# A change to a kernel

A Trainium2 kernel in raw Bass. Each change is traced through the code before it is run; then its result is given, and at the end why.

## The inputs

From the reference program:

~~~python
kernel_name = 'mk_xattn_ffn_d2_seqx_r4_8ab025'
~~~

The reference program's inputs, by name, type and shape:

~~~text
x: float32 [32, 112, 256]
ctx_1024: float32 [32, 375, 256]
L0_xattn_Wq: float32 [256, 1024]
L0_xattn_Wk: float32 [256, 1024]
L0_xattn_Wv: float32 [256, 1024]
L0_xattn_Wo: float32 [1024, 256]
L0_xattn_bo: float32 [256]
L0_ffn_w1: float32 [1024, 256]
L0_ffn_conv_w: float32 [1024, 1, 3]
L0_ffn_conv_b: float32 [1024]
L0_ffn_w2: float32 [256, 1024]
L1_xattn_Wq: float32 [256, 256]
L1_xattn_Wk: float32 [256, 256]
L1_xattn_Wv: float32 [256, 256]
L1_xattn_Wo: float32 [256, 256]
L1_xattn_q_norm_w: float32 [16]
L1_xattn_k_norm_w: float32 [16]
L1_ffn_w1: float32 [1024, 256]
L1_ffn_b1: float32 [1024]
L1_ffn_w2: float32 [256, 1024]
L1_ffn_b2: float32 [256]
~~~

## The kernel

This version passes the check below. Parts that the changes do not touch are left out, as marked.

~~~python
from contextlib import ExitStack
import numpy as np
import concourse.bass as bass
from concourse import mybir
F32 = mybir.dt.float32
F32R = mybir.dt.float32r
BF16 = mybir.dt.bfloat16
ALU = mybir.AluOpType
ACT = mybir.ActivationFunctionType
AX_X = mybir.AxisListType.X
P = 128
ROUND = 12582912.0
WHOLE = 8388608.0
LN_EPS = 1e-5
RMS_EPS = 1e-6
# ... lines 16 to 19 left out
class Steps:
# ... lines 21 to 28 left out
    def end(self):
        assert self.n == self.per, (self.n, self.per)
    def link(self, eng, ins):
        self.n += 1
        ins.then_inc(self.sem, 1)
        done = self.n if self.round is None else self.round * self.per + (self.base + self.n)
        eng.wait_ge(self.sem, done)
def xattn_ffn_kernel(nc, A, x3_dram, out):
    B, T, D = A["x"].shape
    S = A["ctx"].shape[1]
    INNER = A["wq0"].shape[1]
    F = A["f0w1T"].shape[1]
    H = 16
    DH0 = INNER // H
    DH1 = D // H
    DC = D // P
    IC = INNER // P
    FC = F // P
    KT = 3
    SK = S // KT
    SE = S + S % 2
    HT = 4
    assert SK * KT == S and SK <= P and IC == 8 and FC == 8 and DC == 2 and HT * T <= 512
    CH = 4
    NCH = B // CH
# ... lines 54 to 56 left out
    G = H
    PAIRS = H // 2
    HEADS1 = [8 * c + n for c in range(DC) for n in (0, 4, 2, 6, 1, 5, 3, 7)]
    with ExitStack() as ctx:
        def sb(name, shape, dt=F32):
            return ctx.enter_context(nc.sbuf_tensor(name, shape, dt))
        def sem(name):
            return ctx.enter_context(nc.semaphore(name))
        ps = ctx.enter_context(nc.psum_tensor("ps", [P, 4, 512], F32))
        pt = ctx.enter_context(nc.psum_tensor("pt", [P, 2, 512], F32))
        pa = ctx.enter_context(nc.psum_tensor("pa", [P, 2, 512], F32))
        pt_b0, pt_b1 = (pt[:, n, :].bitcast(BF16) for n in range(2))
        pa_b0 = pa[:, 0, :].bitcast(BF16)
        ident = sb("ident", [P, P])
        identb = sb("identb", [P, P], BF16)
        ones = sb("ones", [P, P])
        mask1 = sb("mask1", [P, 4])
# ... lines 74 to 83 left out
        wk0 = [sb(f"wk0_{n}", [P, DC, INNER], F32R) for n in ("hi", "lo")]
        wv0 = [sb(f"wv0_{n}", [P, DC, INNER], F32R) for n in ("hi", "lo")]
# ... lines 86 to 102 left out
        cT = [sb(f"cT_{n}", [P, DC, SE], F32R) for n in ("hi", "lo")]
# ... lines 104 to 109 left out
        x3_all = room[0:T, 0:B * D].rearrange("p (b d) -> p b d", b=B)
# ... lines 111 to 125 left out
        xn = sb("xn", [T, D])
# ... lines 127 to 131 left out
        am = sb("am", [T, 8])
# ... lines 133 to 141 left out
        qsq = hr[:, 0:D]
        q1b = sb("q1b", [T, D])
        qrs = sb("qrs", [T, 3, H])
        kT1 = sb("kT1", [P, DC, S])
        v1 = sb("v1", [SK, KT, H // 2, 4, DH1])
        q1 = q0_room[:, IC * T:IC * T + DC * 4 * T].rearrange("p (c m t) -> p c m t", c=DC, m=4)
        nmx = sb("nmx", [T, 2 * H])
        rsum = sb("rsum", [T, 2 * H])
# ... lines 150 to 159 left out
        scaled = flat(prob_first)[:, 0:CH * D].rearrange("p (c d) -> p c d", c=CH)
        outc = flat(probT)[0:T, 0:CH * D].rearrange("p (c d) -> p c d", c=CH)
        row_scale = flat(z)[0:T, 0:2 * B].rearrange("p (n b) -> p n b", n=2)
        x3n = hr[:, :].rearrange("p (c d) -> p c d", c=CH)
# ... lines 164 to 171 left out
        row2 = flat(th)[0:T, NCH * FC:NCH * FC + 2 * D].rearrange("p (n d) -> p n d", n=2)
        dg2 = flat(z)[:, 2 * B:2 * B + 2 * D].rearrange("p (n d) -> p n d", n=2)
        names = (
            "const_in wk0_in wv0_in wkv1_in f0w1_in f0w2_in late_in w_hi w_lo ident_ready zeros_ready "
            "wsum_ready wsum_done w_quant f1w1_in f1w2_in "
            "x_in ctx_in cT_ready cT_hi cT_lo k0_ready k0_sb v0_ready v0_sb var0 rstd0 xn0_ready xT0_ready xT0_sb "
            "q0_ready q0_sb xbo_ready scores maxed exped recip normed pT pT_even pT_odd pv o_sb wo_ready x1_ready "
            "var1 rstd1 xq_ready diag_ready xqT_ready rb_ready xqT_sb rb_sb kv1_ready kv1_sb h_ready h_sb conv0 "
            "conv_ready tanh_ready y_ready yT_ready am_ready hr_ready hq_ready hqT_ready hqT_sb ffn_ready x2_ready "
            "var2 rstd2 xn2_ready xn2T_ready xn2T_sb q1_ready q1_sq q1_var q1_rstd q1_rope q1T_ready q1_sb q1_sb_act "
            "k1_sq k1_var k1_rope k1T_ready k1T_sb wo1_ready x3_ready x3_out dve_steps pool_steps "
            "dve_end wT_ready wT_sb rstd3 g_ready g_used x3_in x3_last scales3 xn3_ready xq3_ready xq3T_ready xq3T_sb hA_ready "
            "hA_max row_ready row_sb hB_ready hB_relu hB_q o3_ready o3_scaled x3b_ready o3_sum o3_out"
        ).split()
# ... lines 186 to 191 stand in the diff
        def pair_of(i, part):
            if part == OPENING:
# ... lines 194 to 202 stand in the diff
        def _(sp):
            def load_w(dst, src, name):
                sp.dma_start(dst, src).then_inc(s[name], 16)
            def load_ctx(k):
                sp.dma_start(ctok[:], A["ctx"][k].rearrange("(k p) d -> p k d", p=SK)).then_inc(s["ctx_in"], 16)
            def load_x(k):
                sp.dma_start(xin[:], A["x"][k]).then_inc(s["x_in"], 16)
            load_w(ident[:], A["ident"], "ident_ready")
# ... lines 211 to 219 left out
            sp.wait_ge(s["w_lo"], 1)
            load_w(stage[0][:, 0:DC * 2 * D], A["wkv1"].rearrange("(c p) n -> p c n", p=P), "wkv1_in")
            sp.wait_ge(s["w_lo"], 2)
# ... lines 223 to 228 left out
            sp.wait_ge(s["w_lo"], 3)
            load_w(stage[0][:], A["f0w2T"].rearrange("(c p) n -> p c n", p=P), "f0w2_in")
            sp.wait_ge(s["w_quant"], 1)
            load_w(stage[1][:], A["f1w1"].rearrange("(c p) n -> p c n", p=P), "f1w1_in")
            sp.wait_ge(s["w_quant"], 2)
            load_w(stage[0][:], A["f1w2"].rearrange("(c p) n -> p c n", p=P), "f1w2_in")
            def next_inputs(k):
                sp.wait_ge(s["cT_ready"], k * DC)
                load_ctx(k)
                sp.wait_ge(s["xn0_ready"], k)
                sp.wait_ge(s["xbo_ready"], k)
                load_x(k)
            def store_rows(b):
                sp.wait_ge(s["x3_ready"], b + 2)
                sp.dma_start(x3_dram[b], x3[:]).then_inc(s["x3_out"], 16)
# ... lines 244 to 249 left out
            def load_rows(first, end, name):
                sp.dma_start(x3_all[:, first:end, :], x3_rows[:, first:end, :]).then_inc(s[name], 16)
            sp.wait_ge(s["x3_out"], 16 * (B - 1) + 16)
            sp.wait_ge(s["pv"], at(0, CLOSING, B - 1))
            load_rows(0, EARLY, "x3_in")
            sp.wait_ge(s["k1T_ready"], B * DC)
            load_rows(EARLY, B - CH, "x3_in")
            store_rows(B - 1)
            sp.wait_ge(s["x3_out"], 16 * B + 16)
# ... lines 259 to 273 stand in the diff
                if loop:
                    pe.wait_ge(s["x3_ready"], k)
                for c, slot in ((0, 3), (1, 0)):
                    if loop and c == 1:
                        pe.wait_ge(s["kv1_sb"], k * KT - (KT - 1))
                    for t in range(KT):
                        last = pe.transpose(ps[:, slot, t * SK:(t + 1) * SK], ctok[:, t, c * P:(c + 1) * P],
                                            ident[0:SK, 0:SK])
                    last.then_inc(s["cT_ready"], 1)
            def k0_proj(k, pieces, loop):
                if 0 in pieces:
                    pe.wait_ge(s["cT_lo"], k * DC + DC)
                    if loop:
                        pe.wait_ge(s["kv1_sb"], k * KT)
# ... lines 288 to 304 stand in the diff
                for c in range(DC):
                    last = pe.transpose(ps[:, 0, c * T:(c + 1) * T], xn0[:, c * P:(c + 1) * P], ident[0:T, 0:T])
                last.then_inc(s["xT0_ready"], 1)
# ... lines 308 to 315 left out
            def scores(i, part, b):
                layer, p = pair_of(i, part)
                if part != OPENING or i >= 2:
                    pe.wait_ge(s["exped"], at(i - 1, part, b))
# ... lines 320 to 329 left out
            def turn(i, part, b):
                for n in range(2):
                    pe.wait_ge(s["normed"], 2 * at(i, part, b) + n + 1)
                    if part != OPENING or i >= 1:
                        pe.wait_ge(s["pT_odd" if n else "pT_even"], at(i, part, b))
# ... lines 335 to 338 left out
            def values0(i, part, b):
                p = pair_of(i, part)[1]
                pe.wait_ge(s["pT_even"], at(i + 1, part, b))
                pe.wait_ge(s["pT_odd"], at(i + 1, part, b))
# ... lines 343 to 349 left out
                last.then_inc(s["pv"], 1)
            def values1(i, part, b):
                p = pair_of(i, part)[1]
                pe.wait_ge(s["pT_even"], at(i + 2, part, b))
                pe.wait_ge(s["pT_odd"], at(i + 2, part, b))
# ... lines 355 to 362 left out
                last.then_inc(s["pv"], 2)
# ... lines 364 to 366 left out
            def wo1_product(b):
                pe.wait_ge(s["o_sb"], b * 3 + 3)
                for c in range(DC):
                    last = pe.matmul(ps[0:T, 3, 0:D], oT1[:, c, :], wo1[:, c, :], start=(c == 0), stop=(c == DC - 1))
                last.then_inc(s["wo1_ready"], 1)
            def wo0_product(b, half):
                pe.wait_ge(s["o_sb"], b * 3 + (half + 1))
                for j in range(HT * half, HT * half + HT):
# ... lines 375 to 380 stand in the diff
                    if part != OPENING and pair_of(i + AHEAD, part) == (1, HT):
                        pe.wait_ge(s["q1_sb_act"], b + 1)
# ... lines 383 to 395 stand in the diff
                    if i >= 3 and i % 2 == 1 and pair_of(i - 3, part)[0] == 0:
                        values0(i - 3, part, b)
                        values0(i - 2, part, b)
                    if i >= 3 and pair_of(i - 3, part) in ((1, 0), (1, 2), (1, 4), (1, 6)):
                        values1(i - 3, part, b)
                    if part != CLOSING and i >= count - 2:
                        k = 0 if part == OPENING else b + 1
                        if i == count - 2:
                            pe.wait_ge(s["exped"], at(count - 1, part, b))
                        kv1_proj(k, i - (count - 2))
                if part != CLOSING:
                    pe.wait_ge(s["exped"], at(count, part, b))
                    kv1_proj(k, 2)
                if part == MIDDLE:
                    wo1_product(b)
                turn(count - 1, part, b)
                if part == CLOSING:
                    values1(PAIRS - 2, part, b)
                    wo1_product(b)
                else:
                    values0(count - 2, part, b)
                    wo0_product(k, 0)
            def rest(b, last_batch):
                values0(G - 1, MIDDLE, b - 1)
                if not last_batch:
# ... lines 421 to 433 stand in the diff
                        last = pe.matmul(pt[:, j // HT, (j % HT) * T:(j % HT + 1) * T], f0w1[:, c, j * P:(j + 1) * P],
                                         xqT[:, c, :], start=(c == 0), stop=(c == DC - 1))
                    if j % HT == HT - 1:
                        last.then_inc(s["h_ready"], 1)
# ... lines 438 to 443 stand in the diff
                    last = pe.transpose(pa[0:T, j // HT, (j % HT) * P:(j % HT + 1) * P], th[:, j, :], ident[:])
                    if j % HT == HT - 1:
# ... lines 446 to 452 stand in the diff
                        pe.wait_ge(s["hq_ready"], b * 2 + (j // HT + 1))
                    last = pe.transpose((pt_b0, pt_b1)[j // HT][:, (j % HT) * T:(j % HT + 1) * T],
# ... lines 455 to 475 left out
                if not last_batch:
                    pe.wait_ge(s["q0_sb"], b * 2 + 3)
                    scores(0, MIDDLE, b)
                pe.wait_ge(s["k1T_sb"], b * DC + DC)
                pe.wait_ge(s["xn2T_sb"], b + 1)
                for c in range(DC):
                    last = pe.matmul(pa[0:T, 0, 0:D], xn2T[:, c, :], wq1[:, c, :], start=(c == 0), stop=(c == DC - 1))
# ... lines 483 to 498 stand in the diff
                        scores(i, CLOSING, b)
            def weight_sum(n):
                pe.wait_ge(s["wsum_ready"], n + 1)
                pe.matmul(pt[:, 0, n:n + 1], ones[:], wmean[:, n:n + 1], start=True, stop=True)\
# ... lines 503 to 522 left out
            pe.wait_ge(s["k0_sb"], IC)
# ... lines 524 to 545 left out
            pe.transpose(pt[0:1, 0, 0:T], t8[0:T, 0, 0:1], ident[0:T, 0:T]).then_inc(s["g_ready"], 1)
            pe.wait_ge(s["g_used"], 2)
            pe.matmul(pt[:, 1, 0:1], ones[0:1, :], t8[0:1, 1, 0:1], start=True, stop=True).then_inc(s["g_ready"], 1)
# ... lines 549 to 555 left out
            def transpose_rows(c):
# ... lines 557 to 562 left out
                last.then_inc(s["xq3T_ready"], 1)
            transpose_rows(0)
            for c in range(NCH):
                pe.wait_ge(s["xq3T_sb"], c + 2)
                for i in range(4):
                    u = c * 4 + i
                    if u >= 3:
                        pe.wait_ge(s["hA_max"], u)
# ... lines 571 to 574 left out
            pe.transpose(pt[0:1, 0, 0:P], t8[:, 2, 0:1], ident[:]).then_inc(s["g_ready"], 1)
            pe.wait_ge(s["g_used"], 4)
            pe.matmul(pt[:, 1, 0:1], ones[0:1, :], t8[0:1, 3, 0:1], start=True, stop=True).then_inc(s["g_ready"], 1)
            def hidden_again(c, i):
                u = c * 4 + i
                if u >= 2:
                    pe.wait_ge(s["hB_relu"], 2 * u - 2)
                hidden(c, i, hidden_b[u % 2]).then_inc(s["hB_ready"], 1)
            def second(c, n):
                if n == 0:
                    pe.wait_ge(s["hB_q"], c * 4 + 6)
                if n % 2 == 0:
                    pe.wait_ge(s["o3_scaled"], c * 2 + (n // 2 + 1))
                dst = (pt if n < 2 else pa)[0:T, n % 2, 0:D]
# ... lines 589 to 591 left out
                if n % 2 == 1:
                    last.then_inc(s["o3_ready"], 1)
# ... lines 594 to 596 left out
            pe.wait_ge(s["row_sb"], 1)
            for n in range(2):
                last = pe.matmul(pa[0:T, n, 0:D], ones[:, 0:T], dg2[:, n, :], start=True, stop=True)
            last.then_inc(s["row_ready"], 1)
            pe.wait_ge(s["row_sb"], 2)
# ... lines 602 to 609 left out
        def _(act):
            def copy(dst, src):
                return act.activation(dst, src, ACT.Copy)
            def ctx_hi(k):
                for c, slot in ((0, 3), (1, 0)):
                    act.wait_ge(s["cT_ready"], k * DC + (c + 1))
                    copy(cT[0][:, c, 0:S], ps[:, slot, 0:S]).then_inc(s["cT_hi"], 1)
            def k0_copy(k, pieces):
                for j in pieces:
                    act.wait_ge(s["k0_ready"], k * IC + (j + 1))
                    copy(kT0[:, j, 0:S], ps[:, (j + 1) % 4, 0:S]).then_inc(s["k0_sb"], 1)
            def x0_copy(k):
                act.wait_ge(s["xT0_ready"], k + 1)
                copy(xn0T[:], ps[:, 0, 0:DC * T].rearrange("p (c t) -> p c t", c=DC)).then_inc(s["xT0_sb"], 1)
            def v0_copy(k, pieces):
                for i in pieces:
                    act.wait_ge(s["v0_ready"], k * 6 + (i + 1))
                    copy(v0[0:SK, i // 2, (i % 2) * 512:(i % 2 + 1) * 512], v0_bank(i))\
                        .then_inc(s["v0_sb"], 1)
            def turned(i, part, b):
                act.wait_ge(s["pT"], 2 * at(i, part, b) + 1)
                copy(probT[:, 2 * (i % 4), :, :], pt[0:SK, 0, 0:KT * T].rearrange("p (k t) -> p k t", k=KT))\
                    .then_inc(s["pT_even"], 1)
            def exps(i, part, b):
                layer, p = pair_of(i, part)
                act.wait_ge(s["maxed"], at(i + 1, part, b))
                if layer == 1 and p % 2 == 0:
                    act.wait_ge(s["q1_rstd"], b * 4 + (p // 2 + 1))
                if part != OPENING or i >= 4:
                    act.wait_ge(s["pT"], 2 * at(i - 3, part, b))
                for n in range(2):
                    g = layer * H + 2 * p + n
                    h = HEADS1[2 * p + n]
                    scale = 1.0 if layer == 0 else qrs[:, 2, h:h + 1]
                    ins = act.activation(prob(i, n), ps[0:T, 2 * (i % 2) + n, 0:S], ACT.Exp, bias=nmx[:, g:g + 1],
                                         scale=scale, accum_out=rsum[:, g:g + 1])
                ins.then_inc(s["exped"], 1)
            def kv1_copy(b, t):
                act.wait_ge(s["kv1_ready"], b * KT + (t + 1))
                copy(k1[:, t, :], ps[0:SK, t, 0:D])
                act.activation(k1a[:, t, :], ps[0:SK, t, 0:D], ACT.Square)
                copy(v1[:, t, :, 0:4:3, :], ps[0:SK, t, D:2 * D].rearrange("p (j o e) -> p j o e", o=2, e=DH1))\
                    .then_inc(s["kv1_sb"], 1)
            def attention(part, b):
# ... lines 654 to 660 stand in the diff
                        copy(oT[:, 0:HT, :], pa[:, 0, 0:HT * T].rearrange("p (j t) -> p j t", j=HT))\
                            .then_inc(s["o_sb"], 1)
                    if i >= 1:
# ... lines 664 to 669 stand in the diff
                if part != CLOSING:
                    kv1_copy(k, 2)
                    act.wait_ge(s["pv"], at(count, part, b))
# ... lines 673 to 680 stand in the diff
                    ctx_hi(b + 1)
                    k0_copy(b + 1, range(0, 4))
                act.wait_ge(s["xqT_ready"], b + 1)
                copy(xqT[:], pt_b0[:, 0:DC * T].rearrange("p (c t) -> p c t", c=DC)).then_inc(s["xqT_sb"], 1)
                act.wait_ge(s["rb_ready"], b + 1)
                copy(rb[:], pa[:, 1, 0:T]).then_inc(s["rb_sb"], 1)
                if not last_batch:
                    k0_copy(b + 1, [4])
                for j in range(FC):
                    if j % HT == 0:
                        act.wait_ge(s["h_sb"], b * 2 + (j // HT + 1))
                    act.activation(z[:, j, :], hp[:, j, 0:T], ACT.Identity, bias=convb[:, j:j + 1],
                                   scale=convw[:, j, 0:1]).then_inc(s["conv0"], 1)
# ... lines 694 to 705 left out
                act.activation(hr[:, F // 2:F], pa[0:T, 1, :], ACT.Copy, scale=am[:, 4:5]).then_inc(s["hr_ready"], 1)
# ... lines 707 to 712 left out
                for c in range(DC):
                    act.wait_ge(s["k1T_ready"], b * DC + (c + 1))
                    copy(kT1[:, c, :], pa[:, c, 0:S]).then_inc(s["k1T_sb"], 1)
                if not last_batch:
                    v0_copy(b + 1, [3])
                act.wait_ge(s["xn2T_ready"], b + 1)
                copy(xn2T[:], pt[:, 0, 0:DC * T].rearrange("p (c t) -> p c t", c=DC)).then_inc(s["xn2T_sb"], 1)
                if not last_batch:
                    exps(0, MIDDLE, b)
                act.wait_ge(s["q1_ready"], b + 1)
                act.wait_ge(s["q1_rope"], b + 1)
# ... lines 724 to 737 stand in the diff
                act.wait_ge(s[arrived], 16)
                copy(flat(dst[0], F32R), src).then_inc(s["w_hi"], 1)
                if n == 0:
# ... lines 741 to 767 left out
            def centre(c):
                for n in range(CH):
                    row = x3_all[:, bass.ds(c * CH + n, 1), :].rearrange("p a d -> p (a d)")
                    act.activation(x3n[:, n, :], row, ACT.Relu,
                                   bias=row_scale[:, 1, bass.ds(c * CH + n, 1)],
                                   scale=row_scale[:, 0, bass.ds(c * CH + n, 1)]).then_inc(s["xn3_ready"], 1)
            def xqT3_copy(c):
                act.wait_ge(s["xq3T_ready"], c + 1)
# ... lines 776 to 786 left out
            act.wait_ge(s["xq3_ready"], NCH - 1)
# ... lines 788 to 790 left out
            def relu(c, i):
                u = c * 4 + i
                act.wait_ge(s["hB_ready"], u + 1)
                if u >= 4:
                    act.wait_ge(s["hB_q"], u - 1)
                for f in range(2):
                    n = 2 * i + f
                    act.activation(hrel[u % 4][:, f, :], hidden_b[u % 2][:, f, :], ACT.Relu,
                                   bias=t8[:, 5, n:n + 1], scale=t8[:, 4, n:n + 1]).then_inc(s["hB_relu"], 1)
            for i in range(4):
                relu(0, i)
            act.wait_ge(s["row_ready"], 1)
            copy(row2[:], pa[0:T, 0:2, 0:D]).then_inc(s["row_sb"], 1)
# ... lines 804 to 807 left out
        def _(dve):
            step = Steps(s["dve_steps"], DVE_STEPS)
            def link(ins):
                step.link(dve, ins)
# ... lines 812 to 830 left out
            def turned(i, part, b):
                dve.wait_ge(s["pT"], 2 * at(i, part, b) + 2)
# ... lines 833 to 835 left out
            def row_max(i, part, b):
                layer, p = pair_of(i, part)
                g = layer * H + 2 * p
                dve.wait_ge(s["scores"], at(i + 1, part, b))
                top = dve.tensor_reduce(nmx[:, g:g + 2], ps[0:T, 2 * (i % 2):2 * (i % 2) + 2, 0:S], AX_X, ALU.max,
                                        negate=True)
                if layer == 1:
# ... lines 843 to 845 left out
                    for n in range(2):
                        h = HEADS1[2 * p + n]
                        top = dve.tensor_scalar(nmx[:, g + n:g + n + 1], nmx[:, g + n:g + n + 1], qrs[:, 2, h:h + 1],
                                                None, ALU.mult)
                top.then_inc(s["maxed"], 1)
            def row_sum(i, part, b):
                layer, p = pair_of(i, part)
# ... lines 853 to 858 stand in the diff
                                  AX_X, ALU.add).then_inc(s["k1_sq"], 1)
            def quantise(dst, src, tmp, n, eps):
                link(dve.tensor_reduce(am[:, n:n + 1], src, AX_X, ALU.max, apply_absolute_value=True))
                link(dve.tensor_scalar(am[:, n:n + 1], am[:, n:n + 1], eps, 1.0 / 127.0, ALU.max, ALU.mult))
                link(dve.reciprocal(am[:, n + 1:n + 2], am[:, n:n + 1]))
                link(dve.tensor_scalar(tmp, src, am[:, n + 1:n + 2], ROUND, ALU.mult, ALU.add))
                return dve.tensor_scalar(dst, tmp, ROUND, 127.0, ALU.subtract, ALU.min)
# ... lines 866 to 883 left out
            def x3_step(n, b):
                if n == 0:
                    dve.wait_ge(s["wo1_ready"], b + 1)
                    dve.wait_ge(s["x3_out"], b * 16 + 16)
                    dve.tensor_tensor(x3[:], ps[0:T, 3, 0:D], x2[:], ALU.add).then_inc(s["x3_ready"], 1)
# ... lines 889 to 896 left out
                else:
                    link(dve.tensor_copy(mr[:, bass.ds(b, 1), :].rearrange("p a c -> p (a c)"), st[:, 3, 0:2]))
            def attention(part, b):
                count = G if part == MIDDLE else PAIRS
                k = 0 if part == OPENING else b + 1
                for i in range(count):
                    if part == OPENING and i in (2, 4, 6):
# ... lines 904 to 911 stand in the diff
                    k1_squares(k, 0)
                    k1_squares(k, 1)
                turned(count - 1, part, b)
                if part != CLOSING:
                    k1_squares(k, 2)
                    dve.wait_ge(s["k1_sq"], k * KT + KT)
                    dve.tensor_scalar(krs[:, 1, :], krs[:, 0, :], 1.0 / DH1, RMS_EPS, ALU.mult, ALU.add)\
                        .then_inc(s["k1_var"], 1)
                if part == MIDDLE:
                    for n in range(5):
                        x3_step(n, b)
            def scales(n, part):
# ... lines 924 to 934 left out
                else:
                    dve.tensor_scalar(wnat[n], w, ROUND, ROUND, ALU.add, ALU.subtract).then_inc(s["dve_end"], 1)
            def rest(b, last_batch):
# ... lines 938 to 948 left out
                dve.tensor_tensor(x1[:], pa[0:T, 0, 0:D], xbo[:], ALU.add).then_inc(s["x1_ready"], 1)
# ... lines 950 to 952 left out
                quantise(xq[:], xn[:], xr[:], 0, A8_EPS).then_inc(s["xq_ready"], 1)
                link(dve.tensor_scalar(am[:, 2:3], am[:, 0:1], wmean[0:T, 2:3], None, ALU.mult))
                dve.tensor_scalar(diag[:], ident[0:T, 0:T], am[:, 2:3], None, ALU.mult).then_inc(s["diag_ready"], 1)
                dve.wait_ge(s["rb_sb"], b + 1)
                for n in range(2):
                    dve.wait_ge(s["h_ready"], b * 2 + (n + 1))
                    dve.tensor_tensor(hp[:, HT * n:HT * n + HT, 1:T + 1],
                                      pt[:, n, 0:HT * T].rearrange("p (j t) -> p j t", j=HT),
                                      rb[:].unsqueeze(1).to_broadcast([P, HT, T]), ALU.mult).then_inc(s["h_sb"], 1)
# ... lines 962 to 965 left out
                for n in range(2):
                    for tap in (1, 2):
                        for j in range(HT * n, HT * n + HT):
                            if tap == 1:
                                dve.wait_ge(s["conv0"], b * FC + (j + 1))
                            ins = dve.scalar_tensor_tensor(z[:, j, :], hp[:, j, tap:tap + T], convw[:, j, tap:tap + 1],
# ... lines 972 to 974 left out
                        else:
                            ins.then_inc(s["conv_ready"], 1)
                for n in range(2):
                    dve.wait_ge(s["tanh_ready"], b * 2 + (n + 1))
                    half = slice(HT * n * T, (HT * n + HT) * T)
                    dve.scalar_tensor_tensor(flat(th)[:, half], flat(th)[:, half], 1.0, flat(z)[:, half], ALU.add,
                                             ALU.mult).then_inc(s["y_ready"], 1)
                for n, m in ((0, 3), (1, 6)):
                    dve.wait_ge(s["yT_ready"], b * 2 + (n + 1))
                    ins = dve.tensor_reduce(am[:, m:m + 1], pa[0:T, n, :], AX_X, ALU.max, apply_absolute_value=True)
                    if n == 0:
                        link(ins)
                        ins = dve.tensor_scalar(am[:, m:m + 1], am[:, m:m + 1], 2 * A8_EPS, None, ALU.max)
                link(ins)
                link(dve.tensor_scalar(am[:, 3:4], am[:, 3:4], am[:, 6:7], 1.0 / 127.0, ALU.max, ALU.mult))
                dve.reciprocal(am[:, 4:5], am[:, 3:4]).then_inc(s["am_ready"], 1)
# ... lines 991 to 995 left out
                dve.tensor_scalar(hq[:, hi], hr[:, hi], ROUND, ROUND, ALU.add, ALU.subtract).then_inc(s["hq_ready"], 1)
# ... lines 997 to 1006 left out
                normalise(xn[:], x2[:], 2, b).then_inc(s["xn2_ready"], 1)
# ... lines 1008 to 1013 left out
                dve.tensor_tensor(q1b[:].rearrange("p (h e) -> p h e", h=H),
                                  pa[0:T, 0, 0:D].rearrange("p (h e) -> p h e", h=H),
                                  ropq[:, 0:1, :].to_broadcast([T, H, DH1]), ALU.mult)
                q = pa[0:T, 0, 0:D].rearrange("p (h o e) -> p h o e", h=H, o=2)
                sin = ropq[:, 1:2, :].rearrange("p a (o e) -> p a o e", o=2)
                link(dve.tensor_tensor(xr[:].rearrange("p (h o e) -> p h o e", h=H, o=2), q[:, :, ::-1, :],
                                       sin.to_broadcast([T, H, 2, DH1 // 2]), ALU.mult))
# ... lines 1021 to 1036 stand in the diff
            dve.memset(ones[:], 1.0)
            dve.memset(cT[0][:].bitcast(F32), 0.0)
            dve.memset(cT[1][:].bitcast(F32), 0.0)
# ... lines 1040 to 1051 stand in the diff
            dve.wait_ge(s["w_hi"], 1)
            dve.tensor_tensor(flat(wk0[1], F32R), stage[0][:], flat(wk0[0]), ALU.subtract).then_inc(s["w_lo"], 1)
            ctx_lo(0)
            dve.wait_ge(s["w_hi"], 2)
            dve.tensor_tensor(flat(wv0[1], F32R), stage[1][:], flat(wv0[0]), ALU.subtract).then_inc(s["w_lo"], 1)
# ... lines 1057 to 1092 left out
            dve.tensor_scalar(mr[:, B - 1:B, 1], mr[:, B - 1:B, 1], LN_EPS, None, ALU.add).then_inc(s["dve_end"], 1)
# ... lines 1094 to 1097 left out
            dve.tensor_reduce(t8[0:T, 0, 0:1], mx3[:], AX_X, ALU.max).then_inc(s["g_used"], 1)
# ... lines 1099 to 1131 left out
            def round_rows(c):
                dve.wait_ge(s["xn3_ready"], c * CH + CH)
                dve.tensor_scalar(xq3, x3n, ROUND, ROUND, ALU.add, ALU.subtract).then_inc(s["xq3_ready"], 1)
            def largest(c, i):
                dve.wait_ge(s["hA_ready"], c * 4 + (i + 1))
                dve.tensor_reduce(mxh[:, c, 2 * i:2 * i + 2], hidden_a[(c * 4 + i) % 3], AX_X, ALU.max)\
                    .then_inc(s["hA_max"], 1)
# ... lines 1139 to 1150 stand in the diff
            hm = t8[:, 8, 0:FC]
            link(dve.tensor_reduce(hm, mxh.rearrange("p c f -> p f c"), AX_X, ALU.max))
            link(dve.tensor_tensor(hm, hm, t8[:, 4, 0:FC], ALU.mult))
            link(dve.tensor_tensor(hm, hm, t8[:, 5, 0:FC], ALU.add))
            link(dve.tensor_reduce(t8[:, 9, 0:1], hm, AX_X, ALU.max))
            dve.tensor_scalar(t8[:, 2, 0:1], t8[:, 9, 0:1], 0.0, None, ALU.max).then_inc(s["g_used"], 1)
            spread(1)
            link(dve.tensor_scalar(t8[:, 14, 0:1], pt[:, 1, 0:1], U8_EPS, 1.0 / 255.0, ALU.max, ALU.mult))
# ... lines 1159 to 1163 left out
            def round_hidden(c, i):
                u = c * 4 + i
                dve.wait_ge(s["hB_relu"], 2 * u + 2)
                if c >= 2:
                    dve.wait_ge(s["o3_ready"], 2 * c - 2)
                dve.tensor_scalar(hq3[c % 2 * 2 + i // 2][:, i % 2 * 2:i % 2 * 2 + 2, :], hrel[u % 4], ROUND, ROUND, ALU.add, ALU.subtract)\
# ... lines 1170 to 1176 stand in the diff
            round_hidden(0, 0)
            link(bias_signed(ss2, DC, bq2))
            round_hidden(0, 1)
            for n, src in ((0, ss2), (1, bq2)):
                for d in range(DC):
                    last = dve.tensor_scalar(dg2[:, n, d * P:(d + 1) * P], ident[:], src[:, d:d + 1], None, ALU.mult)
            last.then_inc(s["row_sb"], 1)
            round_hidden(0, 2)
            round_hidden(0, 3)
            dve.wait_ge(s["row_sb"], 2)
# ... lines 1187 to 1193 left out
        def _(pool):
# ... lines 1195 to 1199 left out
            def add_bias(k):
                pool.wait_ge(s["x_in"], k * 16 + 16)
                pool.tensor_tensor(xbo[:], xin[:], bo[:], ALU.add).then_inc(s["xbo_ready"], 1)
            def attention(part, b, first, end):
                for i in range(first, end):
                    layer, p = pair_of(i, part)
                    pool.wait_ge(s["recip"], at(i + 1, part, b))
                    for n in range(2):
                        g = layer * H + 2 * p + n
                        pool.tensor_tensor(prob(i, n), prob(i, n), rinv[:, g:g + 1].to_broadcast([T, S]),
                                           ALU.mult).then_inc(s["normed"], 1)
            def rest(b, last_batch):
# ... lines 1212 to 1215 left out
                for t in range(KT):
# ... lines 1217 to 1219 left out
                    for e, o in ((lo, hi), (hi, lo)):
                        ins = pool.tensor_tensor(heads(k1a[:, t, :], e), heads(k1[:, t, :], o),
# ... lines 1222 to 1233 left out
                if not last_batch:
                    pool.wait_ge(s["x1_ready"], b + 1)
                    add_bias(b + 1)
                if last_batch:
                    pool.wait_ge(s["dve_end"], 1)
                    pool.tensor_tensor(mr[:, 0:B - 1, 1], mr[:, 0:B - 1, 1], nhalf[0:T, 0:B - 1], ALU.pow)\
# ... lines 1240 to 1259 stand in the diff
            add_bias(0)
            attention(OPENING, 0, 0, PAIRS)
            with pool.Fori(0, B - 1) as b:
                rest(b, False)
                step.end()
            rest(B - 1, True)
            pool.wait_ge(s["dve_end"], 4)
            pool.tensor_tensor(mr[:, B - 1:B, 1], mr[:, B - 1:B, 1], nhalf[0:T, 0:1], ALU.pow).then_inc(s["rstd3"], 1)
            pool.wait_ge(s["row_sb"], 2)
            pool.wait_ge(s["xq3_ready"], NCH)
# ... lines 1270 to 1282 stand in the diff
    ang = positions.astype(f)[:, None] * freqs[None, :]
    cos, sin = np.cos(ang).astype(f), np.sin(ang).astype(f)
    return np.stack([np.concatenate([cos, cos], -1), np.concatenate([-sin, sin], -1)], 1)
def kernel(x, ctx_1024, L0_xattn_Wq, L0_xattn_Wk, L0_xattn_Wv, L0_xattn_Wo, L0_xattn_bo, L0_ffn_w1, L0_ffn_conv_w,
# ... lines 1287 to 1290 left out
    B, T, D = x.shape
    S = ctx_1024.shape[1]
    F = L0_ffn_w1.shape[0]
    H, KT = 16, 3
    DH0, DH1 = L0_xattn_Wq.shape[1] // H, D // H
# ... lines 1296 to 1330 left out
~~~

## The check

Each version is built for the chip and then run in the instruction-level simulator with its race detector on. The run must end, and the outputs must be finite and agree with the reference within bounds. A version can fail by a data race, a semaphore race, a deadlock, NaN or inf, wrong values, a read of memory that it has not written, or a refusal by the build. The simulator fills memory that was never written with NaN and refuses most reads of bytes that still belong to an earlier tile.

## Change 1, to the kernel above

~~~diff
--- before.py
+++ after.py
@@ -186,6 +186,7 @@
         s = {n: sem(n) for n in names}
         block = ctx.enter_context(nc.Block())
         AHEAD = 2
+        LEAD = 4
         def v0_bank(i):
             return (ps[0:SK, 1, :], ps[0:SK, 2, :], ps[0:SK, 3, :], ps[0:SK, 3, :], pt[0:SK, 1, :], pa[0:SK, 0, :])[i]
         OPENING, MIDDLE, CLOSING = range(3)
@@ -194,9 +195,9 @@
                 return 0, i
             if part == CLOSING:
                 return 1, i
-            if i < AHEAD:
+            if i < LEAD:
                 return 0, i
-            return (1, i - AHEAD) if i < AHEAD + PAIRS else (0, i - PAIRS)
+            return (1, i - LEAD) if i < LEAD + PAIRS else (0, i - PAIRS)
         def at(i, part, b):
             return i if part == OPENING else b * G + (PAIRS + i)
         @block.sync
@@ -259,15 +260,16 @@
             load_rows(B - CH, B, "x3_last")
             out_rows = out.rearrange("(c n) t d -> c t n d", n=CH)
             with sp.Fori(0, NCH) as c:
-                sp.wait_ge(s["o3_sum"], c + 2)
-                sp.dma_start(out_rows[c], outc).then_inc(s["o3_out"], 16)
-            sp.wait_ge(s["o3_out"], 16 * NCH + 16)
+                for n in range(2):
+                    sp.wait_ge(s["o3_sum"], c * 2 + (n + 3))
+                    sp.dma_start(out_rows[c][:, 2 * n:2 * n + 2, :], outc[:, 2 * n:2 * n + 2, :]).then_inc(s["o3_out"], 16)
+            sp.wait_ge(s["o3_out"], 32 * NCH + 32)
         @block.tensor
         def _(pe):
-            def exact3(dst, left, right, more=None):
-                terms = [(l, r, c) for l, r in ((1, 0), (0, 1), (0, 0)) for c in range(DC)]
-                for n, (l, r, c) in enumerate(terms):
-                    last = pe.matmul(dst, left(l, c), right(r, c), start=(n == 0), stop=(n == len(terms) - 1))
+            TERMS = [(l, r, c) for l, r in ((1, 0), (0, 1), (0, 0)) for c in range(DC)]
+            def exact3(dst, left, right, first=0, end=len(TERMS)):
+                for n, (l, r, c) in list(enumerate(TERMS))[first:end]:
+                    last = pe.matmul(dst, left(l, c), right(r, c), start=(n == 0), stop=(n == len(TERMS) - 1))
                 return last
             def ctx_transpose(k, loop):
                 pe.wait_ge(s["ctx_in"], k * 16 + 16)
@@ -288,17 +290,21 @@
                 for j in pieces:
                     if j >= 4:
                         pe.wait_ge(s["k0_sb"], k * IC + (j - 3))
-                    exact3(ps[:, (j + 1) % 4, 0:SE], lambda l, c: wk0[l][:, c, j * P:(j + 1) * P],
-                           lambda r, c: cT[r][:, c, :]).then_inc(s["k0_ready"], 1)
+                    k0_terms(j).then_inc(s["k0_ready"], 1)
+            def k0_terms(j, first=0, end=len(TERMS)):
+                return exact3(ps[:, (j + 1) % 4, 0:SE], lambda l, c: wk0[l][:, c, j * P:(j + 1) * P],
+                              lambda r, c: cT[r][:, c, :], first, end)
             def v0_proj(k, pieces):
                 for i in pieces:
                     if i < 3:
                         pe.wait_ge(s["k0_sb"], k * IC + (i + 5))
                     elif i == 3:
                         pe.wait_ge(s["v0_sb"], k * 6 + 3)
-                    t, half = i // 2, i % 2
-                    exact3(v0_bank(i), lambda l, c: cT[l][:, c, t * SK:(t + 1) * SK],
-                           lambda r, c: wv0[r][:, c, half * 512:(half + 1) * 512]).then_inc(s["v0_ready"], 1)
+                    v0_terms(i).then_inc(s["v0_ready"], 1)
+            def v0_terms(i, first=0, end=len(TERMS)):
+                t, half = i // 2, i % 2
+                return exact3(v0_bank(i), lambda l, c: cT[l][:, c, t * SK:(t + 1) * SK],
+                              lambda r, c: wv0[r][:, c, half * 512:(half + 1) * 512], first, end)
             def x0_transpose(k):
                 pe.wait_ge(s["k0_sb"], k * IC + IC)
                 pe.wait_ge(s["xn0_ready"], k + 1)
@@ -375,6 +381,11 @@
                     last = pe.matmul(pa[0:T, 0, 0:D], oT[:, j, :], wo0[:, j, :], start=(j == 0), stop=(j == IC - 1))
                 if half == 1:
                     last.then_inc(s["wo_ready"], 1)
+            def query_turn(b):
+                pe.wait_ge(s["q1_rope"], b + 1)
+                for c in range(DC):
+                    last = pe.transpose((pt[:, 0], pa[:, 1])[c][:, 0:T], q1b[:, c * P:(c + 1) * P], ident[0:T, 0:T])
+                last.then_inc(s["q1T_ready"], 1)
             def attention(part, b):
                 count = G if part == MIDDLE else PAIRS
                 for i in range(count):
@@ -383,13 +394,15 @@
                     if i + AHEAD < count:
                         scores(i + AHEAD, part, b)
                     if part == MIDDLE and i == 0:
+                        query_turn(b)
                         pe.wait_ge(s["q1_sq"], b + 1)
                         v0_proj(b + 1, [5])
                     if part == MIDDLE and i == 1:
+                        pe.wait_ge(s["q1_sb"], b + 1)
                         pe.wait_ge(s["v0_sb"], b * 6 + 11)
                     if i >= 1:
                         turn(i - 1, part, b)
-                    if part == MIDDLE and i == AHEAD + 1:
+                    if part == MIDDLE and i == 3:
                         pe.wait_ge(s["v0_sb"], b * 6 + 12)
                     if part == MIDDLE and pair_of(i - 3, part) == (0, HT):
                         pe.wait_ge(s["o_sb"], b * 3 + 3)
@@ -421,13 +434,17 @@
                     ctx_transpose(b + 1, True)
                 wo0_product(b, 1)
                 if not last_batch:
-                    k0_proj(b + 1, range(0, 5), True)
+                    k0_proj(b + 1, range(0, 4), True)
+                    pe.wait_ge(s["k0_sb"], b * IC + (IC + 1))
+                    k0_terms(4, 0, 3)
                 pe.wait_ge(s["xq_ready"], b + 1)
                 for c in range(DC):
                     last = pe.transpose(pt_b0[:, c * T:(c + 1) * T], xq[:, c * P:(c + 1) * P], identb[0:T, 0:T])
                 last.then_inc(s["xqT_ready"], 1)
                 pe.wait_ge(s["diag_ready"], b + 1)
                 pe.matmul(pa[:, 1, 0:T], ones[0:T, :], diag[:], start=True, stop=True).then_inc(s["rb_ready"], 1)
+                if not last_batch:
+                    k0_terms(4, 3).then_inc(s["k0_ready"], 1)
                 pe.wait_ge(s["xqT_sb"], b + 1)
                 for j in range(FC):
                     for c in range(DC):
@@ -438,6 +455,8 @@
                 if not last_batch:
                     k0_proj(b + 1, [5, 6, 7], True)
                     v0_proj(b + 1, [0, 1])
+                    pe.wait_ge(s["k0_sb"], b * IC + (IC + 7))
+                    v0_terms(2, 0, 2)
                 for j in range(FC):
                     if j % HT == 0:
                         pe.wait_ge(s["y_ready"], b * 2 + (j // HT + 1))
@@ -446,7 +465,7 @@
                         last.then_inc(s["yT_ready"], 1)
                 if not last_batch:
                     x0_transpose(b + 1)
-                    v0_proj(b + 1, [2])
+                    v0_terms(2, 2).then_inc(s["v0_ready"], 1)
                     q0_proj(b + 1, 0)
                 for j in range(FC):
                     if j % HT == 0:
@@ -483,16 +502,11 @@
                 last.then_inc(s["q1_ready"], 1)
                 if not last_batch:
                     v0_proj(b + 1, [4])
-                pe.wait_ge(s["q1_rope"], b + 1)
-                for c in range(DC):
-                    last = pe.transpose((pt[:, 0], pa[:, 1])[c][:, 0:T], q1b[:, c * P:(c + 1) * P], ident[0:T, 0:T])
-                last.then_inc(s["q1T_ready"], 1)
-                if not last_batch:
                     pe.wait_ge(s["v0_sb"], b * 6 + 10)
                     pe.wait_ge(s["q0_sb"], b * 2 + 4)
                     scores(1, MIDDLE, b)
-                    pe.wait_ge(s["q1_sb"], b + 1)
                 else:
+                    query_turn(b)
                     pe.wait_ge(s["x3_ready"], b + 1)
                     pe.wait_ge(s["q1_sb"], b + 1)
                     for i in range(AHEAD):
@@ -654,7 +668,7 @@
                 count = G if part == MIDDLE else PAIRS
                 k = 0 if part == OPENING else b + 1
                 for i in range(count):
-                    if part == MIDDLE and i == AHEAD + PAIRS + 2:
+                    if part == MIDDLE and i == LEAD + PAIRS + 2:
                         o1_copy(part, b)
                     if part != CLOSING and i == count - 2:
                         act.wait_ge(s["pv"], at(count - HT, part, b))
@@ -664,6 +678,10 @@
                         turned(i - 1, part, b)
                     if i + AHEAD < count:
                         exps(i + AHEAD, part, b)
+                        if part == MIDDLE and i == 0:
+                            v0_copy(b + 1, [5])
+                        if part == MIDDLE and i == 2:
+                            query_copies(b)
                     elif part != CLOSING:
                         kv1_copy(k, i - (count - 2))
                 turned(count - 1, part, b)
@@ -673,8 +691,13 @@
                     copy(oT[:, HT:IC, :], pa[:, 1, 0:HT * T].rearrange("p (j t) -> p j t", j=HT)).then_inc(s["o_sb"], 1)
                 else:
                     o1_copy(part, b)
+            def query_copies(b):
+                act.wait_ge(s["q1T_ready"], b + 1)
+                for m in range(4):
+                    ins = act.activation(q1[:, 1, m, :], pa[:, 1, 0:T], ACT.Copy, scale=mask1[:, m:m + 1])
+                ins.then_inc(s["q1_sb_act"], 1)
             def o1_copy(part, b):
-                act.wait_ge(s["pv"], at(PAIRS + (AHEAD if part == MIDDLE else 0), part, b))
+                act.wait_ge(s["pv"], at(PAIRS + (LEAD if part == MIDDLE else 0), part, b))
                 copy(oT1[:], pa[:, 1, 0:DC * T].rearrange("p (j t) -> p j t", j=DC)).then_inc(s["o_sb"], 1)
             def rest(b, last_batch):
                 if not last_batch:
@@ -724,14 +747,10 @@
                 act.activation(qsq, pa[0:T, 0, 0:D], ACT.Square).then_inc(s["q1_sq"], 1)
                 if not last_batch:
                     v0_copy(b + 1, [4])
-                act.wait_ge(s["q1T_ready"], b + 1)
-                for m in range(4):
-                    ins = act.activation(q1[:, 1, m, :], pa[:, 1, 0:T], ACT.Copy, scale=mask1[:, m:m + 1])
-                ins.then_inc(s["q1_sb_act"], 1)
                 if not last_batch:
                     exps(1, MIDDLE, b)
-                    v0_copy(b + 1, [5])
                 else:
+                    query_copies(b)
                     for i in range(AHEAD):
                         exps(i, CLOSING, b)
             for n, (dst, src, arrived) in enumerate(((wk0, stage[0][:], "wk0_in"), (wv0, stage[1][:], "wv0_in"))):
@@ -853,6 +872,15 @@
                 g = layer * H + 2 * p
                 dve.wait_ge(s["exped"], at(i + 1, part, b))
                 dve.reciprocal(rinv[:, g:g + 2], rsum[:, g:g + 2]).then_inc(s["recip"], 1)
+            def query_masks(b):
+                dve.wait_ge(s["q1T_ready"], b + 1)
+                dve.tensor_tensor(q1[:, 0, :, :], pt[:, 0, 0:T].unsqueeze(1).to_broadcast([P, 4, T]),
+                                  mask1[:].unsqueeze(2).to_broadcast([P, 4, T]), ALU.mult).then_inc(s["q1_sb"], 1)
+            def query_squares(b):
+                dve.wait_ge(s["q1_sq"], b + 1)
+                link(dve.tensor_reduce(qrs[:, 0, :], qsq.rearrange("p (h e) -> p h e", e=DH1), AX_X, ALU.add))
+                dve.tensor_scalar(qrs[:, 1, :], qrs[:, 0, :], 1.0 / DH1, RMS_EPS, ALU.mult, ALU.add)\
+                    .then_inc(s["q1_var"], 1)
             def k1_squares(b, t):
                 dve.wait_ge(s["kv1_sb"], b * KT + (t + 1))
                 dve.tensor_reduce(krs[:, 0, t * H:(t + 1) * H], k1a[:, t, :].rearrange("p (h e) -> p h e", e=DH1),
@@ -904,8 +932,12 @@
                         ternary(1, i // 2 + 1)
                     if i + AHEAD < count:
                         row_max(i + AHEAD, part, b)
+                    if part == MIDDLE and i == 0:
+                        query_masks(b)
                     if i + 1 < count:
                         row_sum(i + 1, part, b)
+                    if part == MIDDLE and i == 0:
+                        query_squares(b)
                     if i >= 1:
                         turned(i - 1, part, b)
                 if part != CLOSING:
@@ -1021,16 +1053,10 @@
                 dve.tensor_tensor(q1b[:], q1b[:], xr[:], ALU.add).then_inc(s["q1_rope"], 1)
                 if not last_batch:
                     row_sum(0, MIDDLE, b)
-                dve.wait_ge(s["q1T_ready"], b + 1)
-                dve.tensor_tensor(q1[:, 0, :, :], pt[:, 0, 0:T].unsqueeze(1).to_broadcast([P, 4, T]),
-                                  mask1[:].unsqueeze(2).to_broadcast([P, 4, T]), ALU.mult).then_inc(s["q1_sb"], 1)
-                if not last_batch:
                     row_max(1, MIDDLE, b)
-                dve.wait_ge(s["q1_sq"], b + 1)
-                link(dve.tensor_reduce(qrs[:, 0, :], qsq.rearrange("p (h e) -> p h e", e=DH1), AX_X, ALU.add))
-                dve.tensor_scalar(qrs[:, 1, :], qrs[:, 0, :], 1.0 / DH1, RMS_EPS, ALU.mult, ALU.add)\
-                    .then_inc(s["q1_var"], 1)
-                if last_batch:
+                else:
+                    query_masks(b)
+                    query_squares(b)
                     for i in range(AHEAD):
                         row_max(i, CLOSING, b)
                     row_sum(0, CLOSING, b)
@@ -1040,12 +1066,12 @@
             dve.memset(hp[:], 0.0)
             dve.memset(x3[:], 0.0).then_inc(s["x3_out"], 16)
             dve.memset(xr[:], 0.0).then_inc(s["x3_ready"], 1)
-            dve.memset(am[:], 0.0).then_inc(s["o3_out"], 16)
+            dve.memset(am[:], 0.0).then_inc(s["o3_out"], 32)
             dve.memset(lneps[:], LN_EPS).then_inc(s["xq3T_sb"], 1)
             dve.memset(diag[:], 0.0).then_inc(s["hA_max"], 2)
             dve.memset(rb[:], 0.0).then_inc(s["hB_q"], 2)
             dve.memset(mx3[:], 0.0).then_inc(s["o3_scaled"], 2)
-            dve.memset(rsum[:], 0.0).then_inc(s["o3_sum"], 1)
+            dve.memset(rsum[:], 0.0).then_inc(s["o3_sum"], 2)
             dve.memset(v1[:], 0.0)
             dve.memset(nhalf[:], -0.5).then_inc(s["zeros_ready"], 1)
             dve.wait_ge(s["zeros_ready"], 1)
@@ -1139,12 +1165,16 @@
             round_rows(0)
             link(dve.tensor_scalar(t8[:, 4, 0:FC], t8[:, 6, 0:FC], t8[:, 13, 0:1], None, ALU.mult))
             link(bias(t8[:, 4, 0:FC], f1b1[:], FC, t8[:, 5, 0:FC]))
+            def next_rows(c):
+                dve.wait_ge(s["xq3T_ready"], c + 1)
+                round_rows(c + 1)
             for c in range(NCH):
+                if 0 < c < NCH - 1:
+                    next_rows(c)
                 largest(c, 0)
                 largest(c, 1)
-                if c < NCH - 1:
-                    dve.wait_ge(s["xq3T_ready"], c + 1)
-                    round_rows(c + 1)
+                if c == 0:
+                    next_rows(c)
                 largest(c, 2)
                 largest(c, 3)
             dve.wait_ge(s["hA_max"], 4 * NCH + 2)
@@ -1170,7 +1200,8 @@
                     .then_inc(s["hB_q"], 1)
             def scale_out(c, n):
                 dve.wait_ge(s["o3_ready"], 2 * c + (n + 1))
-                dve.wait_ge(s["o3_sum"], c + 1)
+                if c >= 1:
+                    dve.wait_ge(s["o3_sum"], 2 * c + (n + 1))
                 dve.tensor_tensor(scaled[:, 2 * n:2 * n + 2, :], (pt, pa)[n][0:T, :, 0:D],
                                   row2[:, 0:1, :].to_broadcast([T, 2, D]), ALU.mult).then_inc(s["o3_scaled"], 1)
             bias_whole(ss2, f1b2[:], DC)
@@ -1240,20 +1271,26 @@
                         .then_inc(s["rstd3"], 1)
                 inverse_root(2, b)
                 if not last_batch:
-                    attention(MIDDLE, b, 0, 1)
+                    attention(MIDDLE, b, 0, 2)
                 pool.wait_ge(s["q1_var"], b + 1)
                 def query_root(n):
                     part = slice(8 * (n // 2) + n % 2, 8 * (n // 2) + 8, 2)
                     pool.tensor_tensor(qrs[:, 2, part], qrs[:, 1, part], nhalf[0:T, 0:4], ALU.pow)\
                         .then_inc(s["q1_rstd"], 1)
                 part = CLOSING if last_batch else MIDDLE
-                for n in range(2):
-                    query_root(n)
-                attention(part, b, 1 if part == MIDDLE else 0, 2)
-                query_root(2)
-                attention(part, b, 2, 3)
-                query_root(3)
-                attention(part, b, 3, G if part == MIDDLE else PAIRS)
+                if part == MIDDLE:
+                    for n in range(4):
+                        query_root(n)
+                        attention(part, b, n + 2, n + 3)
+                    attention(part, b, 6, G)
+                else:
+                    query_root(0)
+                    query_root(1)
+                    attention(part, b, 0, 2)
+                    query_root(2)
+                    attention(part, b, 2, 3)
+                    query_root(3)
+                    attention(part, b, 3, PAIRS)
             pool.wait_ge(s["zeros_ready"], 1)
             inverse_root(0, 0)
             pool.wait_ge(s["const_in"], 144)
@@ -1270,13 +1307,16 @@
             pool.wait_ge(s["x3_in"], 32)
             pool.wait_ge(s["x3_last"], 16)
             with pool.Fori(0, NCH) as c:
-                pool.wait_ge(s["o3_sum"], c + 1)
-                pool.tensor_tensor(x3n, x3_all[:, bass.ds(c * CH, CH), :],
-                                   row2[:, 1:2, :].to_broadcast([T, CH, D]), ALU.add).then_inc(s["x3b_ready"], 1)
-                pool.wait_ge(s["x3b_ready"], c + 1)
-                pool.wait_ge(s["o3_scaled"], c * 2 + 4)
-                pool.wait_ge(s["o3_out"], c * 16 + 16)
-                pool.tensor_tensor(outc, scaled, x3n, ALU.add).then_inc(s["o3_sum"], 1)
+                for n in range(2):
+                    half = slice(2 * n, 2 * n + 2)
+                    pool.wait_ge(s["o3_sum"], c * 2 + (n + 1))
+                    pool.tensor_tensor(x3n[:, half, :], x3_all[:, bass.ds(c * CH + 2 * n, 2), :],
+                                       row2[:, 1:2, :].to_broadcast([T, 2, D]), ALU.add).then_inc(s["x3b_ready"], 1)
+                    pool.wait_ge(s["x3b_ready"], c * 2 + (n + 1))
+                    pool.wait_ge(s["o3_scaled"], c * 2 + (n + 3))
+                    pool.wait_ge(s["o3_out"], c * 32 + (16 * n + 16))
+                    pool.tensor_tensor(outc[:, half, :], scaled[:, half, :], x3n[:, half, :], ALU.add)\
+                        .then_inc(s["o3_sum"], 1)
 def _rope_table(theta, positions, width):
     f = np.float32
     freqs = np.power(f(theta), -np.arange(0, width, 2, dtype=f) / f(width)).astype(f)
~~~

### Trace

1. Hunks in order.
- LEAD=4; `pair_of` MIDDLE becomes layer 0 pairs 0-3 at i=0..3, layer 1 at 4..11, layer 0 pairs 4-7 at 12..15.
- SP tail: two half stores per trip on `o3_out`, gated by `o3_sum`.
- `exact3` takes term ranges. k0 piece 4 (ps bank 1) and v0 piece 2 (ps bank 3) are split around other PE work.
- `query_turn` (pt bank 0, pa bank 1) moves to MIDDLE i=0; the `q1_sb` wait moves to i=1.
- ACT: `v0_copy [5]` moves to i=0, `query_copies` to i=2, `o1_copy` to i=14.
- DVE: `query_masks` and `query_squares` move to i=0.
- Initial counts become `o3_out` 32 and `o3_sum` 2. `next_rows` is earlier for c>0. `scale_out` waits per half.
- Pool: query roots are interleaved; the final loop works by halves of `x3n`, `outc` and `scaled`.

2. Pair order and `pv`. PE runs values0(0,1) at i=3, values0(2,3) at i=5, values1(4),(6),(8),(10) at i=7,9,11,13, values0(12,13) at i=15, 14 after the loop and 15 in `rest`. `pv` reaches at(12) at i=13. ACT `o1_copy` at i=14 waits at(8+4)=at(12), and the next wait, at(count-HT), is also at(12). `values1(10)` needs `pT_even` at(12), given by turned(11) in ACT's i=12, so there is no cycle. `o_sb` goes 3b+3 (o1), then 3b+4 (first half), as `wo1_product` and `wo0_product` expect. v1 is rewritten by `kv1_copy` only after at(12), hence after its last reader.

3. Does pa bank 0 stay safe? v0 piece 5 sits there; PE waits `v0_sb` b*6+12 at i=3, before values0(0). No printed writer touches pa bank 0 between i=5 and the oT copy. The four-slot probT ring holds too: slot 2 is next written by turned(6), which needs turn(6) on PE at i=7, after values0(2) at i=5.

4. Split groups. k0 piece 4 has bank (4+1)%4=1; `pe.wait_ge(s["k0_sb"], b * IC + (IC + 1))` waits for piece 0 of batch b+1, that bank's previous holder. The intervening PE outputs go to pt bank 0 and pa bank 1, so no other `start` clears bank 1. v0 piece 2 uses ps bank 3, last held by k0 piece 6; the wait for IC+7 covers it. The yT transposes go to pa and the x0 transpose to ps bank 0. Whether ACT copies k0 piece 6 before it needs yT is in left-out lines. Both groups issue their terms in order on PE; the Trainium skill's tensor-engine page says matmuls start and complete in program order.

5. `query_turn` at i=0. pt bank 0 was last read by ACT's xn2T copy and pa bank 1 by the kT1 copy; `xn2T_sb` and `k1T_sb` were waited on before the q1 product. v0 piece 5 overwrites pa bank 0 after `q1_rope` (inside `query_turn`) and `q1_sq`, so both readers are done. turn(0) at i=1 follows `q1_sb`. scores(4), the first layer-1 pair, is at i=2. `q1_sb_act` is awaited at i=6 (pair_of(8)=(1,4)), before values1(4) at i=7 writes pa bank 1. ACT supplies it at i=2, so no cycle.

6. Roots. DVE i=0 runs row_max(2), masks, row_sum(1), squares. Pool attention(0,2) needs recips of 0 and 1, both issued before squares, then waits `q1_var`. Root 0 precedes row_max(4) at DVE i=2. Root 1 follows pair 2 (row_sum(2), i=1) and serves index 6 at i=4. Root 2 follows pair 3 and serves index 8; root 3 follows pair 4 and serves index 10. All are supplied in time. The `link` in `query_squares` remains once per batch, so the Steps total is kept. hr (`qsq`) is not rewritten before the next `rest`. CLOSING keeps its old order.

7. `next_rows`. For c>0, `xq3T_ready` c+1 comes from `transpose_rows(c)`; its call for c>=1 is in left-out lines 571-574. If it is in trip c-1, DVE has already supplied that trip's `hA_max` values, and nothing there needs the moved rounding.

8. Final loop, compute semaphores. `o3_sum` starts at 2, and half (c,n) brings it to 2c+n+3. Pool waits 2c+n+1, the same half of trip c-1. SP waits 2c+n+3, this half. DVE waits 2c+n+1 for c>=1, so `scaled` is free. `o3_scaled` starts at 2, and Pool's 2c+n+3 is exactly DVE's (c,n). `x3b_ready` 2c+n+1 is exact. These close.

9. Final loop, `o3_out`. It starts at 32. In order, stores (0,0) and (0,1) bring it to 48 and 64. Pool waits `pool.wait_ge(s["o3_out"], c * 32 + (16 * n + 16))`: trip 0 waits 16 and 32, already there. Trip 1, n=0 waits 48, meant as store (0,0) before `outc[:, 0:2]` is overwritten. Can anything other than store (0,0) supply those 16? SP issues (0,1) after `o3_sum` 4 only; no wait on `o3_out` lies between the two stores:
`sp.dma_start(out_rows[c][:, 2 * n:2 * n + 2, :], ...).then_inc(s["o3_out"], 16)`.
So both can be in flight on one semaphore.

10. Does another chain force (0,0) to finish first? Pool's (0,1) sum waits `o3_out` 32, the initial value. Pool's (1,0) waits `o3_sum` 3, `x3b_ready` 3 and `o3_scaled` 5, none of which depends on a DMA. Nothing therefore orders completion of (0,0) before increments from (0,1). The Trainium skill's DMA page says a DMA's 16 is counted by engines finishing independently, that with fewer than 16 engines the remainder is posted at once, and that two in-flight DMAs sharing one semaphore can pass a wait before the first has landed. From 32, e.g. 10 increments of (0,0) and 6 of (0,1) reach 48 while (0,0) still reads `outc`.

11. The next trips repeat it: at trip c, n=1 the wait is 32c+32 while store (c,0) may already be issued, so its increments can stand in for part of (c-1,1). At the last trip, (NCH-1,0) waits 32(NCH-1)+16 with both stores of the previous trip possibly outstanding. The old loop had one store in flight: store c was issued only after sum c, which had waited for store c-1. SP's final wait of 32*NCH+32 counts every store and is sound.

12. The reordered attention and split accumulations close on printed waits, apart from left-out lines, the ACT order of step 4 among them. The remaining fault is `o3_out`: a partial-count wait that increments of two unordered stores can meet. Its consequence would be an overwrite of `outc` under a store, but the ambiguous wait is met first, and it is structural rather than dependent on one timing. The forecast is a semaphore race.

Verdict before the run: it fails with a semaphore race (chance of passing: 10 in 100).

### Result

The version failed with a semaphore race.

~~~text
SemaphoreRace: Pool (I-4497) waits for semaphore $216 o3_out >= 48, which can be met by SP (I-141) (incremented it to 48) and also by SP (I-149) (incremented it to 64): on hardware the wait may pass after either.
~~~

## Trying a fix

Steps 9 to 11 found this: Pool's wait for `o3_out` >= 48 is trip 1, n=0, and SP I-141 and I-149 are the two half stores. Each half needs its own count, which keeps both stores in flight; every later trip and SP's final wait follow suit.

~~~diff
--- before.py
+++ after.py
@@ -182,5 +182,5 @@
             "k1_sq k1_var k1_rope k1T_ready k1T_sb wo1_ready x3_ready x3_out dve_steps pool_steps "
             "dve_end wT_ready wT_sb rstd3 g_ready g_used x3_in x3_last scales3 xn3_ready xq3_ready xq3T_ready xq3T_sb hA_ready "
-            "hA_max row_ready row_sb hB_ready hB_relu hB_q o3_ready o3_scaled x3b_ready o3_sum o3_out"
+            "hA_max row_ready row_sb hB_ready hB_relu hB_q o3_ready o3_scaled x3b_ready o3_sum o3_out o3_out_hi"
         ).split()
         s = {n: sem(n) for n in names}
@@ -263,6 +263,8 @@
                 for n in range(2):
                     sp.wait_ge(s["o3_sum"], c * 2 + (n + 3))
-                    sp.dma_start(out_rows[c][:, 2 * n:2 * n + 2, :], outc[:, 2 * n:2 * n + 2, :]).then_inc(s["o3_out"], 16)
-            sp.wait_ge(s["o3_out"], 32 * NCH + 32)
+                    sp.dma_start(out_rows[c][:, 2 * n:2 * n + 2, :], outc[:, 2 * n:2 * n + 2, :])\
+                        .then_inc(s[("o3_out", "o3_out_hi")[n]], 16)
+            sp.wait_ge(s["o3_out"], 16 * NCH + 16)
+            sp.wait_ge(s["o3_out_hi"], 16 * NCH + 16)
         @block.tensor
         def _(pe):
@@ -1067,5 +1069,5 @@
             dve.memset(x3[:], 0.0).then_inc(s["x3_out"], 16)
             dve.memset(xr[:], 0.0).then_inc(s["x3_ready"], 1)
-            dve.memset(am[:], 0.0).then_inc(s["o3_out"], 32)
+            dve.memset(am[:], 0.0).then_inc(s["o3_out"], 16)
             dve.memset(lneps[:], LN_EPS).then_inc(s["xq3T_sb"], 1)
             dve.memset(diag[:], 0.0).then_inc(s["hA_max"], 2)
@@ -1073,5 +1075,5 @@
             dve.memset(mx3[:], 0.0).then_inc(s["o3_scaled"], 2)
             dve.memset(rsum[:], 0.0).then_inc(s["o3_sum"], 2)
-            dve.memset(v1[:], 0.0)
+            dve.memset(v1[:], 0.0).then_inc(s["o3_out_hi"], 16)
             dve.memset(nhalf[:], -0.5).then_inc(s["zeros_ready"], 1)
             dve.wait_ge(s["zeros_ready"], 1)
@@ -1315,5 +1317,5 @@
                     pool.wait_ge(s["x3b_ready"], c * 2 + (n + 1))
                     pool.wait_ge(s["o3_scaled"], c * 2 + (n + 3))
-                    pool.wait_ge(s["o3_out"], c * 32 + (16 * n + 16))
+                    pool.wait_ge(s[("o3_out", "o3_out_hi")[n]], c * 16 + 16)
                     pool.tensor_tensor(outc[:, half, :], scaled[:, half, :], x3n[:, half, :], ALU.add)\
                         .then_inc(s["o3_sum"], 1)
~~~

Each semaphore starts at 16 and rises by 16 per trip. Store (c,n) is issued only after sum (c,n), and that sum has waited for store (c-1,n), so one store per semaphore is in flight and no later store can meet the wait. The final waits total both halves. The patch takes one more semaphore, numbered after 216, likely within the 256. The main remaining risk is a fault in the reordered loops that this stop hid. Chance of passing: 87 in 100.

The patched version passed the check.

The run confirms that, with one semaphore per half, the check finds no race and no further fault that the first one hid; the patched version was not run on a chip. The patch cures the fault: each wait is met only by its own half's stores. It keeps both halves in flight and gives up one more semaphore. No other printed place needs mending, and the reordered attention hunks were not tested alone.

## Why change 1 failed

The deciding rule is that an increment which a wait did not count, and which can stand in for one that it counted, is safe only when it is ordered after the wait or after the increments that the wait counted; the high store's were neither. The Trainium skill's DMA page gives the chip's side of it. Before the change, each store followed a sum that had waited for the previous store. On a chip the early pass would let Pool overwrite `outc` under a store still reading it, so harm is possible; not run.

The trace in hindsight. Steps 9 and 10 decided it and hold. Step 11's account of the old loop holds too: sum c waited `c * 16 + 16`, and store c followed sum c.

Step 4 left ACT's order around k0 piece 6 open, and step 7 rested on left-out lines for `transpose_rows`. The patched version keeps both parts unchanged and passed, so the simulator met no fault there; that settles nothing about a chip.

To carry over. When one DMA per trip is split into several on the same semaphore, check for each wait whether it can be met by increments of a DMA that it does not count and that is ordered neither after the wait nor after the DMAs that it counts. If so, give each DMA in flight its own semaphore, or add a wait that orders them.
